# A change to a kernel

A Trainium2 kernel in raw Bass. Each change is traced through the code before it is run; then its result is given, and at the end why.

## The inputs

From the reference program:

~~~python
kernel_name = 'mk_recurrent_d2_jaxref_r8_f7e1cc'
~~~

The reference program's inputs, by name, type and shape:

~~~text
L0_attn_x: float32 [4, 256, 256]
L0_attn_Wq: float32 [256, 256]
L0_attn_Wk: float32 [256, 256]
L0_attn_Wv: float32 [256, 256]
L0_attn_Wo: float32 [256, 256]
L0_ffn_router_weight: float32 [16, 256]
L0_ffn_router_bias: float32 [16]
L0_ffn_gate_up_proj: float32 [16, 256, 512]
L0_ffn_gate_up_proj_bias: float32 [16, 512]
L0_ffn_down_proj: float32 [16, 256, 256]
L0_ffn_down_proj_bias: float32 [16, 256]
L1_attn_Wqk: float32 [256, 256]
L1_attn_bqk: float32 [256]
L1_attn_Wv: float32 [256, 256]
L1_attn_bv: float32 [256]
L1_attn_Wu: float32 [256, 256]
L1_attn_bu: float32 [256]
L1_attn_Wo: float32 [256, 256]
L1_attn_bo: float32 [256]
L1_attn_ln_g: float32 [256]
L1_attn_ln_b: float32 [256]
L1_ffn_router_w: float32 [256, 32]
L1_ffn_w_gate: float32 [32, 256, 96]
L1_ffn_w_up: float32 [32, 256, 96]
L1_ffn_w_down: float32 [32, 96, 256]
L1_ffn_ws_gate: float32 [256, 512]
L1_ffn_ws_up: float32 [256, 512]
L1_ffn_ws_down: float32 [512, 256]
~~~

## The kernel

This version passes the check below. Parts that the changes do not touch are left out, as marked.

~~~python
import concourse.bass as bass
from concourse import mybir
from contextlib import ExitStack
P = 128
D = 256
KD = D // P
TOK = 1024
NTT = TOK // P
TOPK = 4
HEADS, DH = 16, 16
BATCH, SEQ = 4, 256
HALF = 8
MASKED = 1.0e30
E0, F0 = 16, 256
# ... lines 15 to 21 left out
NT0, NT1 = tiles_needed(E0), tiles_needed(E1)
C_ID, C_IOTA, C_TOK, C_MASK, C_TRI, C_BD, C_COS, C_SIN, C_PMOD, C_END = (
    0, 128, 256, 264, 392, 520, 648, 712, 776, 777)
def constants():
# ... lines 26 to 28 left out
    c[:, C_ID:C_ID + P] = p == f
    c[:, C_IOTA:C_IOTA + P] = f
    c[:, C_TOK:C_TOK + NTT] = p + P * np.arange(NTT)[None, :]
    c[:, C_MASK:C_MASK + P] = np.where(f > p, MASKED, 0.0)
    c[:, C_TRI:C_TRI + P] = p < f
# ... lines 34 to 45 left out
def build_program(nc, x, consts, wqkv0, wo0, wr0, rb0, gub0, dnb0, gu0, dn0,
                  wqvu1, b768, wo1, lnrow, bo1, wr1, gu1, dn1, wsgu, wsdn, out):
# ... lines 48 to 50 left out
    with ctx:
        def sb(name, shape, dt=f32):
            return ctx.enter_context(nc.sbuf_tensor(name, shape, dt))
        def sem(name):
            return ctx.enter_context(nc.semaphore(name))
        xn_dram = [nc.dram_tensor(f"xn_rows{n}", (TOK, D), f32, kind="Internal").ap() for n in (0, 1)]
        ys_dram = [nc.dram_tensor(f"sorted_rows{n}", (nt * P, D), f32, kind="Internal").ap()
                   for n, nt in ((0, NT0), (1, NT1))]
        cst = sb("cst", [P, C_END])
        ident = cst[:, C_ID:C_ID + P]
        iota = cst[:, C_IOTA:C_IOTA + P]
        tokid = cst[:, C_TOK:C_TOK + NTT]
        bdiag = cst[:, C_BD:C_BD + P]
        pmod = cst[:, C_PMOD:C_PMOD + 1]
        ident_bf = sb("ident_bf", [P, P], bf16)
        mask_bf = sb("mask_bf", [P, P], bf16)
        tri_bf = sb("tri_bf", [P, P], bf16)
        ones_bf = sb("ones_bf", [P, P], bf16)
        ones_e = sb("ones_e", [P, E1])
        big = sb("experts", [P, E0 * KD * 2 * F0 + E0 * KD * D])
        GU0 = E0 * KD * 2 * F0
        GU1 = E1 * KD * 2 * F1
        gu0_sb, dn0_sb = big[:, 0:GU0], big[:, GU0:]
# ... lines 74 to 82 left out
        wqkv_sb = sb("wqkv", [P, KD, 3 * D])
        wo0_sb = sb("wo0", [P, KD, D])
        b768_sb = sb("b768", [P, 3 * D])
        lnb_sb = sb("lnb", [P, D])
        wr0_sb = sb("wr0", [P, KD, E0])
        wr1_sb = sb("wr1", [P, KD, E1])
        rb0_sb = sb("rb0", [P, E0])
        gub_bf = sb("gub_bf", [96, 2 * F0], bf16)
        dnb_bf = sb("dnb_bf", [96, D], bf16)
        xr = sb("xr", [P, NTT, D])
# ... lines 93 to 139 left out
        gub_f, dnb_f, bsp = til[0:96, 0:512], til[0:96, 512:768], til[0:96, 768:1024].bitcast(bf16)
# ... lines 141 to 146 left out
        rstd = sb("rstd", [P, NTT])
        lgt = sb("lgt", [P, NTT * E1])
        top = sb("top", [P, NTT, 8])
        topi = sb("topi", [P, NTT, 8], u32)
        topf = sb("topf", [P, NTT, TOPK])
        wraw = sb("wraw", [P, NTT, TOPK])
        wsum = sb("wsum", [P, NTT])
        wtop = sb("wtop", [P, NTT, TOPK])
        mcnt = sb("mcnt", [P, NTT * E1], bf16)
        nti = sb("nti", [P, E1], i32)
        nts = sb("nts", [P, E1])
        enda = sb("enda", [P, E1])
        base = sb("base", [P, E1])
        slotf = sb("slotf", [P, NTT * TOPK])
        sloti = sb("sloti", [P, NTT * TOPK], i32)
        slotu = [sb(f"slotu{n}", [P, NTT * TOPK], u32) for n in (0, 1)]
        tq = sb("tq", [P, NTT * TOPK], i32)
        tqf = sb("tqf", [P, NTT * TOPK])
        smf = sb("smf", [P, NTT * TOPK])
        gidx = sb("gidx", [P, NT1], u32)
        wtile = sb("wtile", [P, NT1])
        texcol = sb("texcol", [P, 1])
        texi = sb("texi", [P, NT1], i32)
        selc = sb("selc", [96, NT0], bf16)
        idxs = sb("idxs", [P, 4], u32)
        idx4 = sb("idx4", [P, 2, TOPK], u32)
        stk = sb("stk", [P, 2, 2, SEQ])
        mxs = sb("mxs", [P, 4, 2])
# ... lines 175 to 182 stand in the diff
        s_pool = sem("pool_chain")
        s_dve = sem("dve_chain")
        s_out = sem("out_stored")
        class Layer:
            def __init__(self, n):
                self.n, self.E, self.F, self.NT = n, (E0, E1)[n], (F0, F1)[n], (NT0, NT1)[n]
                self.KF, self.FP = -(-self.F // P), min(self.F, P)
                self.xnT = (xnT0, xnT1)[n]
                self.wr = (wr0_sb, wr1_sb)[n]
                self.ve_ready = sem(f"variances{n}")
                self.sd_ready = sem(f"deviations{n}")
                self.xn_ready = sem(f"xn_ready{n}")
                self.xn_stored = sem(f"xn_stored{n}")
                self.xT_done = sem(f"xnT_done{n}")
                self.xnT_ready = sem(f"xnT_ready{n}")
                self.qkv_done = sem(f"projected{n}")
                self.qkv_read = sem(f"projected_read{n}")
                self.logits_done = sem(f"logits_done{n}")
                self.wexp_in = sem(f"top_logits{n}")
                self.wexp_out = sem(f"top_exps{n}")
                self.m_ready = sem(f"choices{n}")
                self.rank_done = sem(f"ranks_done{n}")
                self.tex_ready = sem(f"tile_experts{n}")
                self.tex_rows = sem(f"tile_experts_everywhere{n}")
                self.eq_ready = sem(f"onehots_equal{n}")
                self.ab_ready = sem(f"onehots_ready{n}")
                self.ab_used = sem(f"onehots_used{n}")
                self.idx_ready = sem(f"tile_lists_ready{n}")
# ... lines 211 to 234 left out
        (s_rope, s_hl, s_hi, s_vst, s_stkT, s_stk, s_sc, s_mx, s_exp, s_pT, s_pTr, s_pv, s_otr, s_oa, s_rec, s_on,
         s_oT, s_oTr, s_wo, s_s, s_fp, s_f, s_fe, s_sil) = map(sem, (
# ... lines 237 to 243 left out
        s_bn1, s_a1n, s_rowm, s_qe, s_f1, s_gate1 = map(sem, (
            "stats1_ready", "a1_gated", "rows_gated", "q_exp", "routed_sum", "gate1_ready"))
        s_z, s_e, s_row1, s_qT1, s_qT1r, s_kv, s_kvr, s_o1, s_a1, s_a1T, s_a1Tr, s_wo1, s_s1, s_shd, s_shsig, s_shr, s_sdn = map(sem, (
# ... lines 247 to 252 left out
        def run_steps(eng, total, body, first, rounds, stages):
            def step(u, g):
                for lag, every, work in stages:
                    v = u - lag
                    if v % every or (g is None and not 0 <= v < total):
                        continue
                    count = body // every
                    if g is None:
                        work(v // every, v // every % count)
                    else:
                        assert 0 <= v and v + body * (rounds - 1) < total
                        work(g * count + v // every, v // every % count)
            lags = [lag for lag, _, _ in stages]
            for u in range(min(lags), first):
                step(u, None)
            with eng.Fori(0, rounds) as g:
                for c in range(body):
                    step(first + c, g)
            for u in range(first + body * rounds, total + max(lags)):
                step(u, None)
        def run_tiles(eng, s, stages, rows=()):
            def slot4(work):
                return lambda t, j: work(t, j % 4)
            body = 8 if s.n else 4
            tile_stages = [(lag, every, slot4(work)) for lag, every, work in stages]
            run_steps(eng, s.NT, body, 8, (s.NT - 8) // body, tile_stages + (list(rows) if s.n else []))
        def run_heads(eng, stages):
            run_steps(eng, BATCH * HEADS, HEADS, 12, BATCH - 1, stages)
# ... lines 281 to 298 stand in the diff
                    sp.dma_start(xn_dram[s.n][i * P:(i + 1) * P, :], xn[:, i, :]).then_inc(s.xn_stored, 16)
            def store_tiles(s):
                rows = ys_dram[s.n].rearrange("(t p) d -> t p d", p=P)
                with sp.Fori(0, s.NT // 4) as g:
                    for j in range(4):
                        t = g * 4 + j
# ... lines 305 to 310 stand in the diff
            sp.wait_ge(L[0].y_done, NT0)
            for c in range(8):
                sp.wait_ge(s_f, c + 1)
                e = slice(c * 4, c * 4 + 4)
                sp.dma_start(gu1_sb.rearrange("p (e n) -> p e n", e=E1)[:, e, :], gu1[:, e, :]).then_inc(s_w1, 16)
                sp.dma_start(dn1_sb.rearrange("p (e n) -> p e n", e=E1)[:, e, :], dn1[:, e, :]).then_inc(s_w1, 16)
            sp.dma_start(wsgu_sb, wsgu).then_inc(s_tab1, 16)
            sp.dma_start(wsdn_sb, wsdn).then_inc(s_tab1, 16)
            sp.dma_start(wo1_sb, wo1).then_inc(s_tab1, 16)
            sp.dma_start(lng_sb, lnrow[0:1, :].partition_broadcast(P)).then_inc(s_tab1, 16)
            sp.dma_start(bo1_sb, bo1.partition_broadcast(P)).then_inc(s_tab1, 16)
            store_xn(L[1])
            store_tiles(L[1])
            for i in range(NTT):
                sp.wait_ge(L[1].g_done, i + 1)
                sp.dma_start(out[i * P:(i + 1) * P, :], xr[:, i, :]).then_inc(s_out, 16)
            sp.wait_ge(s_out, 16 * NTT)
        @block.gpsimd
        def _(po):
            chain = [0]
            def link(ins):
                chain[0] += 1
                ins.then_inc(s_pool, 1)
                po.wait_ge(s_pool, chain[0])
            held = po.alloc_register("held")
            po.reg_mov(held, 0)
            def here():
                po.reg_add(held, held, 0)
            def onehots(s):
                for i in range(NTT):
                    po.wait_ge(s.eq_ready, i + 1)
                    eq = eq4[:, i % 2, :, 0:s.NT]
                    po.tensor_tensor(bmat[:, i % 2, :, s.NT:2 * s.NT], eq, wtop[:, i, :].unsqueeze(2).broadcast_to([P, TOPK, s.NT]), ALU.mult)
                    po.tensor_tensor(bmat[:, i % 2, :, 0:s.NT], eq, tokid[:, i:i + 1].unsqueeze(2).broadcast_to([P, TOPK, s.NT]), ALU.mult)\
# ... lines 345 to 373 left out
                    four(g + 1 + 2 * mixed)
            def rotate(i, tt, n):
                ct, st = (cst[:, c + 2 * DH * tt:c + 2 * DH * (tt + 1)].rearrange("p (w d) -> p w d", w=2) for c in (C_COS, C_SIN))
                raw = qk_raw[:, bass.ds(i, 1), :].rearrange("p o (w h d) -> p (o w) h d", w=2, d=DH)
                half = DH // 2
                def wide(a, lo, hi):
                    return a[:, :, lo:hi].unsqueeze(2).broadcast_to([P, 2, HEADS, hi - lo])
                po.tensor_tensor(rtmp[:, :, :, 0:half], raw[:, :, :, half:DH], wide(st, 0, half), ALU.mult).then_inc(s_rst, 1)
                po.tensor_tensor(rtmp[:, :, :, half:DH], raw[:, :, :, 0:half], wide(st, half, DH), ALU.mult).then_inc(s_rst, 1)
                po.wait_ge(s_rst, n * 3 + 2)
                here()
                po.tensor_tensor(raw, raw, wide(ct, 0, DH), ALU.mult).then_inc(s_rst, 1)
                po.wait_ge(s_rst, n * 3 + 3)
                here()
                po.tensor_tensor(raw, raw, rtmp[:, :, :, :], ALU.add).then_inc(s_rope, 1)
                po.wait_ge(s_rope, n + 1)
                here()
            def gather_back(s, i, j):
                po.tensor_copy(idx4[:, j, :], slotu[s.n][:, bass.ds(i * TOPK, TOPK)]).then_inc(s.icol4, 1)
                po.wait_ge(s.icol4, i + 1)
                here()
                for k in range(TOPK):
                    po.indirect_dma_start(cg[:, j, k, :], None, ys_dram[s.n],
                                          bass.IndirectOffsetOnAxis(ap=idx4[:, j, k:k + 1], axis=0))\
                      .then_inc(s.cg_full[j], 16)
            def tiles_stored(s):
                for j in range(4):
                    po.wait_ge(s.y_stored[j], 16 * (s.NT // 4))
# ... lines 402 to 414 stand in the diff
            def one(shape):
                a = ones_e[:, 0:1]
                for _ in shape[2:]:
                    a = a.unsqueeze(1)
                return a.broadcast_to(shape)
            def split(b, j):
                if not isinstance(b, int):
                    po.wait_ge(s_stkT, b * 8 + 4 * j - 4)
                    here()
                raw = [qk_raw[:, bass.ds(b * 2 + tt, 1), :].rearrange("p o (w h d) -> p (o w) h d", w=2, d=DH)
                       [:, :, HALF * j:HALF * (j + 1), :] for tt in range(2)]
                def places(tt, w, part):
                    a = parts[j][:, tt, w, :, :]
                    if w == 0:
                        return a.rearrange("p h (r c d) -> p h r c d", r=2, c=2)[:, :, :, part, :]
                    return a.rearrange("p h (c r d) -> p h c r d", r=2, c=2)[:, :, part, :, :]
                def twice(a):
                    return a.unsqueeze(2).broadcast_to([P, HALF, 2, DH])
                for tt in range(2):
                    for w in range(2):
                        po.tensor_tensor(places(tt, w, 0).bitcast(f32r), twice(raw[tt][:, w, :, :]), one([P, HALF, 2, DH]), ALU.mult)\
                          .then_inc(s_hi, 1)
                po.wait_ge(s_hi, b * 8 + 4 * j + 4)
                here()
                for tt in range(2):
                    for w in range(2):
                        ins = po.tensor_tensor(places(tt, w, 1).bitcast(f32r), twice(raw[tt][:, w, :, :]),
                                               places(tt, w, 0), ALU.subtract)
                ins.then_inc(s_hl, 1)
            def values(b, j):
# ... lines 445 to 447 left out
                po.tensor_tensor(vst[:, j, :, :, 0:DH], v_rows[:, bass.ds(b * 2, 2), HALF * DH * j:HALF * DH * (j + 1)]
                                 .rearrange("p t (h d) -> p t h d", d=DH), one([P, 2, HALF, DH]), ALU.mult).then_inc(s_vst, 1)
# ... lines 450 to 473 left out
                fetch(b, 0)
                fetch(b, 1)
                values(b, 1)
                split(b + 1, 0)
                total(b, 0)
                values(b + 1, 0)
                split(b + 1, 1)
                total(b, 1)
            b = BATCH - 1
            fetch(b, 0)
            fetch(b, 1)
            values(b, 1)
            total(b, 0)
            total(b, 1)
            onehots(L[1])
            gather_tiles(L[1])
            tiles_stored(L[1])
            gather_back(L[1], 0, 0)
            for i in range(NTT):
                j = i % 2
                if i + 1 < NTT:
                    gather_back(L[1], i + 1, 1 - j)
                po.wait_ge(L[1].cg_full[j], 64 * (i // 2 + 1))
                po.tensor_tensor(csum.rearrange("p (k n) -> p k n", k=2), cg[:, j, 0:2, :], cg[:, j, 2:4, :], ALU.add)\
                  .then_inc(L[1].cg_read, 1)
                po.wait_ge(L[1].cg_read, i + 1)
                po.tensor_tensor(f1r[:, i, :], csum[:, 0:D], csum[:, D:2 * D], ALU.add).then_inc(s_f1, 1)
# ... lines 501 to 511 stand in the diff
                for i in range(NTT):
                    ac.wait_ge(s.xT_done, i + 1)
                    ac.activation(s.xnT[:, :, i * P:(i + 1) * P],
                                  ps[:, i % 2, 0:D].rearrange("p (k t) -> p k t", k=KD), ACT.Copy)\
                      .then_inc(s.xnT_ready, 1)
            def top_exp(s):
                ac.wait_ge(s.wexp_in, 1)
                ac.activation(wraw[:, :, :], wraw[:, :, :], ACT.Exp).then_inc(s.wexp_out, 1)
            def tiles(s):
                ac.wait_ge(s.idx_ready, 1)
                def turn(t, j):
                    ac.wait_ge(s.xgT_done, t + 1)
                    if not isinstance(t, int) or t >= 2:
                        ac.wait_ge(s.gu_done, t - 1)
                    ac.activation(xgT[:, j % 2, :, :], ps[:, j % 2, 0:D].rearrange("p (k t) -> p k t", k=KD), ACT.Copy)\
                      .then_inc(s.xgT_ready, 1)
                def gate(t, j):
                    if s.n == 0:
                        ac.wait_ge(s.g_ready, t + 1)
                        ac.activation(sig[:, j % 2, 0:s.F], gbuf[:, j % 2, :], ACT.Sigmoid, scale=ALPHA)\
                          .then_inc(s.sig_ready, 1)
                    else:
                        ac.wait_ge(s.gu_done, t + 1)
                        if not isinstance(t, int) or t >= 2:
                            ac.wait_ge(s.h_ready, t - 1)
                        ac.activation(sig[:, j % 2, 0:s.F], ps[:, 2 + j % 2, 0:s.F], ACT.Sigmoid)\
                          .then_inc(s.sig_ready, 1)
# ... lines 539 to 567 left out
            def probs(h, j):
# ... lines 569 to 571 left out
                for tt, cols in ((0, slice(0, P)), (1, slice(P, 3 * P))):
# ... lines 573 to 615 left out
            ac.activation(sd[:, :], sd[:, :], ACT.Sqrt).then_inc(L[1].sd_ready, 1)
# ... lines 617 to 621 left out
                    ac.wait_ge(s_wo1, i - 1)
                ac.activation(a1T[:, i % 2, :, :], ps[:, 6 + i % 2, 0:D].rearrange("p (k t) -> p k t", k=KD), ACT.Copy)\
                  .then_inc(s_a1Tr, 1)
                ac.wait_ge(L[1].f_ready, i + 1)
                if i >= 2:
                    ac.wait_ge(s_gate1, i - 1)
                ac.activation(fsig[:, i % 2, :], f1r[:, i, :], ACT.Sigmoid).then_inc(L[1].fsig_ready, 1)
        @block.tensor
        def _(pe):
            now = [pe.alloc_register(f"expert_now{j}") for j in range(4)]
            before = [pe.alloc_register(f"expert_before{j}") for j in range(4)]
            def turn_and_route(s):
                pe.wait_ge(s_cst, 16)
                pe.wait_ge(s_wr if s.n == 0 else s_small1, 32 if s.n == 0 else 48)
                for i in range(NTT + 1):
                    if i < NTT:
                        pe.wait_ge(s.xn_ready, i + 1)
                        if i >= 2:
                            pe.wait_ge(s.xnT_ready, i - 1)
                        for k in range(KD):
                            mm = pe.transpose(ps[:, i % 2, k * P:(k + 1) * P], xn[:, i, k * P:(k + 1) * P], ident)
                        mm.then_inc(s.xT_done, 1)
                    if i >= 1:
                        pe.wait_ge(s.xnT_ready, i)
                        for k in range(KD):
                            mm = pe.matmul(ps[:, 2, (i - 1) * s.E:i * s.E], s.xnT[:, k, (i - 1) * P:i * P],
                                           s.wr[:, k, :], start=(k == 0), stop=(k == KD - 1))
                mm.then_inc(s.logits_done, 1)
# ... lines 650 to 656 stand in the diff
                    pe.wait_ge(s.qkv_read, (i - 1) * (2 if s.n == 0 else 1))
                b0 = 4 + 2 * (i % 2)
                for n0, n1 in ((0, 512), (512, 768)):
                    for k in range(KD):
                        mm = pe.matmul(psf[:, b0 * 512 + n0:b0 * 512 + n1], s.xnT[:, k, i * P:(i + 1) * P],
                                       wqkv_sb[:, k, n0:n1], start=(k == 0), stop=(k == KD - 1))
                mm.then_inc(s.qkv_done, 1)
            def rank(s):
                pe.wait_ge(s.m_ready, 1)
                pe.wait_ge(s_cbf, 4)
                cnt = mcnt[:, 0:NTT * s.E].rearrange("p (t e) -> p t e", e=s.E)
                out3 = ps[:, 3, 0:NTT * s.E].rearrange("p (t e) -> p t e", e=s.E)
                pe.matmul(out3, tri_bf[:, :], cnt, start=True, stop=False)
                for j in range(NTT - 1):
                    n = NTT - 1 - j
                    pe.matmul(out3[:, j + 1:NTT, :], ones_bf[:, :], cnt[:, j, :].unsqueeze(1).broadcast_to([P, n, s.E]),
                              start=False, stop=(j == NTT - 2))
                for j in range(NTT):
                    mm = pe.matmul(ps[:, 3, 256:256 + s.E], ones_bf[:, :], cnt[:, j, :], start=(j == 0), stop=(j == NTT - 1))
                mm.then_inc(s.rank_done, 1)
            def tile_experts(s):
                pe.wait_ge(s.tex_ready, 1)
                pe.matmul(ps[:, 3, 384:384 + P], texcol[:, :].broadcast_to([P, P]), ident, start=True, stop=True).then_inc(s.tex_rows, 1)
            def place(s, i):
                pe.wait_ge(s.ab_ready, i + 1)
                for k in range(TOPK):
                    mm = pe.matmul(ps[:, 2, 0:2 * s.NT], amat[:, i % 2, k, :], bmat[:, i % 2, k, 0:2 * s.NT],
                                   start=(i == 0 and k == 0), stop=(i == NTT - 1 and k == TOPK - 1))
                mm.then_inc(s.ab_used, 1)
            def tiles(s):
                pe.wait_ge(s.idx_ready, 1)
                pe.wait_ge(s.qkv_read, NTT * (2 if s.n == 0 else 1))
                if s.n == 0:
                    pe.wait_ge(s_w0, 128)
                    pe.wait_ge(s_bsp, 1)
                else:
                    pe.wait_ge(s_w1, 256)
                    pe.wait_ge(s_tab1, 80)
                gu, dn = ((gu0_sb, dn0_sb), (gu1_sb, dn1_sb))[s.n]
# ... lines 696 to 707 left out
                def up(t, j):
# ... lines 709 to 712 left out
                    if s.n == 0:
                        pe.matmul(ps[:, b0, 0:w], selc[:, bass.ds(t, 1)].broadcast_to([96, P]), gub_bf[:, :],
# ... lines 715 to 725 left out
                        mm = pe.transpose(ps[0:s.FP, 4 + j % 2, k * P:(k + 1) * P], hbuf[:, j % 2, k * s.FP:(k + 1) * s.FP], ident)
                    mm.then_inc(s.hT_done, 1)
                def down(t, j):
                    e = pe.snap((now if j == 0 else before)[j], min_val=0, max_val=s.E - 1)
                    if not isinstance(t, int) or t >= 2:
                        pe.wait_ge(s.y_ready, t - 1)
                    if s.n == 0:
                        pe.matmul(ps[:, 6 + j % 2, 0:D], selc[:, bass.ds(t, 1)].broadcast_to([96, P]), dnb_bf[:, :],
                                  start=True, stop=False)
                    pe.wait_ge(s.hT_ready, t + 1)
                    for k in range(s.KF):
                        mm = pe.matmul(ps[:, 6 + j % 2, 0:D], hT[0:s.FP, j % 2, k, :],
                                       dn[0:s.FP, bass.ds(e * (s.KF * D) + k * D, D)],
                                       start=(s.n == 1 and k == 0), stop=(k == s.KF - 1))
                    mm.then_inc(s.y_done, 1)
                run_tiles(pe, s, [(0, 1, turn), (1, 1, up), (0, 4, experts), (2, 1, turn_h), (3, 1, down)])
            turn_and_route(L[0])
            project(L[0], 0)
            project(L[0], 1)
            rank(L[0])
            for i in range(2, 5):
                project(L[0], i)
            tile_experts(L[0])
            for i in range(NTT):
                place(L[0], i)
                if i == 3:
                    project(L[0], 5)
            for i in (6, 7):
# ... lines 754 to 759 stand in the diff
            def turn_stack(n, j):
                if not isinstance(n, int) or n >= 1:
                    pe.wait_ge(s_stk, n)
                half, h = j // 4, 2 * (j % 4)
                for tt in range(2):
                    q, k = (parts[half][:, tt, w, h:h + 2, :].rearrange("p h n -> p (h n)") for w in range(2))
                    pe.transpose(ps[:, 0, tt * P:(tt + 1) * P], q, ident)
                    mm = pe.transpose(ps[:, 0, SEQ + tt * P:SEQ + (tt + 1) * P], k, ident)
                mm.then_inc(s_stkT, 1)
            def stack_in(n, j):
                pe.wait_ge(s_stk, n + 1)
            def scores(h, j):
                if not isinstance(h, int) or h >= 2:
                    pe.wait_ge(s_exp, h - 1)
                bank = ps[:, 1 + j % 2, :]
                rows = slice(64 * (j % 2), 64 * (j % 2) + 64)
                q, k = (stk[rows, j // 2 % 2, w, :].bitcast(f32r) for w in range(2))
                pe.matmul(bank[:, 0:P], q[:, 0:P], k[:, 0:P], start=True, stop=False)
                pe.matmul(bank[:, 0:P], ident_bf[:, :], mask_bf[:, :], start=False, stop=True)
                pe.matmul(bank[:, P:3 * P], q[:, P:2 * P], k[:, :], start=True, stop=False)
                pe.matmul(bank[:, 2 * P:3 * P], ident_bf[:, :], mask_bf[:, :], start=False, stop=True).then_inc(s_sc, 1)
            def turn_probs(h, j):
                if isinstance(h, int) and h >= BATCH * HEADS - 2:
                    pe.wait_ge(s_exp, h + 1)
                for n in range(3):
                    mm = pe.transpose(ps[:, 3 + j % 2, n * P:(n + 1) * P], pr[:, j % 2, n * P:(n + 1) * P], ident)
                mm.then_inc(s_pT, 1)
# ... lines 787 to 811 left out
            def project0(b, j):
                pe.wait_ge(s_oTr, b * 2 + 2)
                for tt in range(2):
                    for k in range(KD):
                        mm = pe.matmul(ps[:, 7, tt * D:(tt + 1) * D], oTs[:, k, tt * P:(tt + 1) * P], wo0_sb[:, k, :],
# ... lines 817 to 886 left out
                    queries(b - 1)
            shared_up(1)
            for i in range(NTT + 1):
                if i < NTT:
                    shared_down(i)
                    pe.wait_ge(s_a1n, i + 1)
                    if i >= 2:
                        pe.wait_ge(s_a1Tr, i - 1)
                    for k in range(KD):
                        mm = pe.transpose(ps[:, 6 + i % 2, k * P:(k + 1) * P], a1r[:, i, k * P:(k + 1) * P], ident)
                    mm.then_inc(s_a1T, 1)
                if i >= 1:
                    pe.wait_ge(s_a1Tr, i)
                    if i == 1:
                        pe.wait_ge(s_shr, 8)
                    if i >= 3:
                        pe.wait_ge(s_s1, i - 2)
                    for k in range(KD):
                        mm = pe.matmul(ps[:, (i - 1) % 2, 0:D], a1T[:, (i - 1) % 2, k, :], wo1_sb[:, k, :],
                                       start=(k == 0), stop=(k == KD - 1))
                    mm.then_inc(s_wo1, 1)
        @block.vector
        def _(ve):
            chain = [0]
            def link(ins):
                chain[0] += 1
                ins.then_inc(s_dve, 1)
                ve.wait_ge(s_dve, chain[0])
# ... lines 915 to 926 stand in the diff
                    ve.tensor_scalar(xn[:, i, :], xr[:, i, :], mv[:, i, 0:1], rstd[:, i:i + 1], ALU.subtract, ALU.mult)\
                      .then_inc(s.xn_ready, 1)
            def route(s):
                E, NT = s.E, s.NT
# ... lines 931 to 936 stand in the diff
                    link(ve.tensor_tensor(lg, out_l, rb0_sb[:, :].unsqueeze(1).broadcast_to([P, NTT, E]), ALU.add))
                else:
                    link(ve.tensor_copy(lg, out_l))
                for i in range(NTT):
                    ins = ve.max(top[:, i, :], lg[:, i, :])
                link(ins)
                ve.tensor_tensor(wraw[:, :, :], top[:, :, 0:TOPK], top[:, :, 0:1].broadcast_to([P, NTT, TOPK]), ALU.subtract)\
                  .then_inc(s.wexp_in, 1)
                for i in range(NTT):
                    ins = ve.max_index(topi[:, i, :], top[:, i, :], lg[:, i, :])
                link(ins)
                link(ve.tensor_copy(topf[:, :, :], topi[:, :, 0:TOPK]))
                oh2 = oh[:, 0:NTT * TOPK * E].rearrange("p (n e) -> p n e", e=E)
                link(ve.tensor_tensor(oh2, iota[:, 0:E].unsqueeze(1).broadcast_to([P, NTT * TOPK, E]),
                                      topf[:, :, :].rearrange("p t k -> p (t k)").unsqueeze(2).broadcast_to([P, NTT * TOPK, E]),
                                      ALU.is_equal))
                with nc.allow_low_precision("zeros and ones: a token's four experts differ"):
                    ve.tensor_reduce(mcnt[:, 0:NTT * E].rearrange("p (t e) -> p t e", e=E), ohv.rearrange("p t k e -> p t e k"),
                                     AX.X, ALU.add).then_inc(s.m_ready, 1)
                ve.wait_ge(s.wexp_out, 1)
                link(ve.tensor_reduce(wsum[:, :], wraw[:, :, :], AX.X, ALU.add))
                link(ve.reciprocal(wsum[:, :], wsum[:, :]))
                link(ve.tensor_tensor(wtop[:, :, :], wraw[:, :, :], wsum[:, :].unsqueeze(2).broadcast_to([P, NTT, TOPK]), ALU.mult))
                ve.wait_ge(s.rank_done, 1)
                link(ve.tensor_scalar(nti[:, 0:E], ps[:, 3, 256:256 + E], float(P - 1), None, ALU.add))
                link(ve.tensor_scalar(nti[:, 0:E], nti[:, 0:E], 7, 7, ALU.arith_shift_right, ALU.logical_shift_left))
                link(ve.tensor_copy(nts[:, 0:E], nti[:, 0:E]))
                link(ve.tensor_tensor_scan(enda[:, 0:E], ones_e[:, 0:E], nts[:, 0:E], 0.0, ALU.mult, ALU.add))
                link(ve.tensor_tensor(base[:, 0:E], enda[:, 0:E], nts[:, 0:E], ALU.subtract))
                link(ve.tensor_tensor(lg, ps[:, 3, 0:NTT * E].rearrange("p (t e) -> p t e", e=E),
                                      base[:, 0:E].unsqueeze(1).broadcast_to([P, NTT, E]), ALU.add))
                link(ve.tensor_tensor(s4, ohv, lg.unsqueeze(2).broadcast_to([P, NTT, TOPK, E]), ALU.mult))
# ... lines 969 to 975 left out
                link(ve.tensor_scalar(nts[:, 0:E], enda[:, 0:E], 1.0 / P, tokid[:, 0:1], ALU.mult, ALU.is_le))
                link(ve.tensor_reduce(texcol[:, :], nts[:, 0:E], AX.X, ALU.add))
                ve.tensor_scalar(texcol[:, :], texcol[:, :], float(E - 1), None, ALU.min).then_inc(s.tex_ready, 1)
                for i in range(NTT):
                    if i >= 2:
                        ve.wait_ge(s.ab_used, i - 1)
                    pick = slice(i * TOPK, (i + 1) * TOPK)
                    ve.tensor_tensor(amat[:, i % 2, :, :], iota.unsqueeze(1).broadcast_to([P, TOPK, P]),
                                     smf[:, pick].unsqueeze(2).broadcast_to([P, TOPK, P]), ALU.is_equal)
                    ve.tensor_tensor(eq4[:, i % 2, :, 0:NT], iota[:, 0:NT].unsqueeze(1).broadcast_to([P, TOPK, NT]),
                                     tqf[:, pick].unsqueeze(2).broadcast_to([P, TOPK, NT]), ALU.is_equal).then_inc(s.eq_ready, 1)
# ... lines 987 to 993 left out
            def tiles(s):
                F = s.F
                def gate(t, j):
                    ve.wait_ge(s.gu_done, t + 1)
                    g, u = ps[:, 2 + j % 2, 0:F], ps[:, 2 + j % 2, F:2 * F]
                    if s.n == 0:
# ... lines 1000 to 1002 left out
                        ve.scalar_tensor_tensor(out=ubuf[:, j % 2, :], in0=ubuf[:, j % 2, :], scalar=1.0, in1=gbuf[:, j % 2, :],
                                                op0=ALU.add, op1=ALU.mult).then_inc(s.h1_ready, 1)
                        ve.wait_ge(s.h1_ready, t + 1)
                        ve.wait_ge(s.sig_ready, t + 1)
                    else:
                        ve.wait_ge(s.sig_ready, t + 1)
                        ve.tensor_tensor(gbuf[:, j % 2, 0:F], sig[:, j % 2, 0:F], g, ALU.mult).then_inc(s.h1_ready, 1)
                        ve.wait_ge(s.h1_ready, t + 1)
                    if not isinstance(t, int) or t >= 2:
                        ve.wait_ge(s.hT_done, t - 1)
                    if s.n == 0:
                        ve.tensor_tensor(hbuf[:, j % 2, :], ubuf[:, j % 2, :], sig[:, j % 2, :], ALU.mult).then_inc(s.h_ready, 1)
                    else:
                        ve.tensor_tensor(hbuf[:, j % 2, 0:F], gbuf[:, j % 2, 0:F], u, ALU.mult).then_inc(s.h_ready, 1)
                def turned(t, j):
                    ve.wait_ge(s.hT_done, t + 1)
                    if not isinstance(t, int) or t >= 2:
                        ve.wait_ge(s.y_done, t - 1)
                    ve.tensor_copy(hT[0:s.FP, j % 2, 0:s.KF, :],
                                   ps[0:s.FP, 4 + j % 2, 0:s.KF * P].rearrange("p (k t) -> p k t", t=P)).then_inc(s.hT_ready, 1)
                def row_bias(w):
                    def work(i, j):
                        row = rows1[:, w, bass.ds(i, 1), :].rearrange("p o n -> p (o n)")
                        ve.tensor_tensor(row, row, b768_sb[:, w * D:(w + 1) * D], ALU.add).then_inc(s_z, 1)
                    return work
                def row_silu(i, j):
                    ve.wait_ge(s_e, i + 1)
                    vu = rows1[:, 1:3, bass.ds(i, 1), :].rearrange("p w o n -> p (w o) n")
                    ve.tensor_tensor(vu, vu, rowsig, ALU.mult).then_inc(s_rowm, 1)
                if s.n == 1:
# ... lines 1033 to 1045 stand in the diff
            def smallest(h, j):
                ve.wait_ge(s_sc, h + 1)
                for tt, cols in ((0, slice(0, P)), (1, slice(P, 3 * P))):
                    ve.tensor_reduce(mxs[:, j % 4, tt:tt + 1], ps[:, 1 + j % 2, cols], AX.X, ALU.min).then_inc(s_mx, 1)
            def probs_turned(h, j):
                ve.wait_ge(s_pT, h + 1)
                ve.tensor_copy(prT[:, j % 2, :], ps[:, 3 + j % 2, 0:3 * P]).then_inc(s_pTr, 1)
            def attended(n, j):
                ve.wait_ge(s_pv, n + 2)
                ve.tensor_copy(otb, ps[:, 5 + j, :]).then_inc(s_otr, 1)
            def scale_rows(n, j):
                ve.wait_ge(s_oa, n + 1)
                o = ps[:, 7, :].rearrange("p (t h d) -> p t h d", t=2, d=32)
                ve.reciprocal(rec[:, :, :], o[:, :, :, DH]).then_inc(s_rec, 1)
                ve.wait_ge(s_rec, n + 1)
                ve.tensor_tensor(ost.rearrange("p t (h d) -> p t h d", d=DH), o[:, :, :, 0:DH],
                                 rec[:, :, :].unsqueeze(3).broadcast_to([P, 2, HALF, DH]), ALU.mult).then_inc(s_on, 1)
            def gate0(b, j):
                ve.wait_ge(s_fe, b + 1)
                ve.scalar_tensor_tensor(out=fsil, in0=ftanh, scalar=1.0, in1=fsum, op0=ALU.add, op1=ALU.mult).then_inc(s_sil, 1)
            def residual(b, j):
                ve.wait_ge(s_sil, b + 1)
                ve.wait_ge(s_wo, b + 1)
                ve.scalar_tensor_tensor(out=fsil, in0=fsil, scalar=0.5, in1=ps[:, 7, :].rearrange("p (t n) -> p t n", t=2),
                                        op0=ALU.mult, op1=ALU.mult).then_inc(s_s, 1)
                ve.wait_ge(s_s, b + 1)
                rows = xr[:, bass.ds(b * 2, 2), :]
                ve.tensor_tensor(rows, rows, fsil, ALU.add).then_inc(s_x1, 1)
            def row_stats(b, j):
                ve.wait_ge(s_x1, b + 1)
                for tt in range(2):
                    ve.bn_stats(bnst[:, bass.ds(b * 2 + tt, 1), :].rearrange("p o n -> p (o n)"),
                                xr[:, bass.ds(b * 2 + tt, 1), :].rearrange("p o n -> p (o n)")).then_inc(s_x1n, 1)
# ... lines 1079 to 1084 left out
            for b in range(BATCH):
                two = slice(2 * b, 2 * b + 2)
# ... lines 1087 to 1090 left out
            def shared(h, m):
                n = 4 * h + m
                ve.wait_ge(s_shsig, n + 1)
                link(ve.tensor_tensor(shs[:, n % 2, :], shs[:, n % 2, :], ps[:, n % 2, :], ALU.mult))
                ve.tensor_tensor(shg[:, h, m, :], shs[:, n % 2, :], ps[:, 2 + n % 2, :], ALU.mult).then_inc(s_shr, 1)
            for m in range(4):
                shared(0, m)
            for b in range(BATCH + 1):
                if b < BATCH:
# ... lines 1100 to 1102 left out
                    ve.tensor_tensor(kvb[:, b % 2, :, :], ps[:, 6 + b % 2, 0:D].rearrange("p (g n) -> p g n", g=2),
                                     bdiag.unsqueeze(1).broadcast_to([P, 2, P]), ALU.mult).then_inc(s_kvr, 1)
# ... lines 1105 to 1115 left out
            link(ve.reciprocal(rstd[:, :], sd[:, :]))
            def norm_gate(i):
                link(ve.tensor_scalar(a1r[:, i, :], a1r[:, i, :], mv[:, i, 0:1], rstd[:, i:i + 1], ALU.subtract, ALU.mult))
                link(ve.tensor_tensor(a1r[:, i, :], a1r[:, i, :], lng_sb, ALU.mult))
                link(ve.tensor_tensor(a1r[:, i, :], a1r[:, i, :], lnb_sb[:, :], ALU.add))
                ve.tensor_tensor(a1r[:, i, :], a1r[:, i, :], u1r[:, i, :], ALU.mult).then_inc(s_a1n, 1)
# ... lines 1122 to 1124 left out
            for i in range(NTT + 2):
# ... lines 1126 to 1131 left out
                if 1 <= i <= NTT:
                    ve.wait_ge(L[1].fsig_ready, i)
                    ve.tensor_tensor(f1r[:, i - 1, :], f1r[:, i - 1, :], fsig[:, (i - 1) % 2, :], ALU.mult).then_inc(s_gate1, 1)
                if i >= 2:
# ... lines 1136 to 1141 left out
                    link(ve.tensor_tensor(row, row, f1r[:, q, :], ALU.mult))
                    ve.tensor_tensor(xr[:, q, :], xr[:, q, :], row, ALU.add).then_inc(L[1].g_done, 1)
def kernel(**inputs):
# ... lines 1145 to 1148 left out
    def rows(w):
# ... lines 1150 to 1156 left out
    arrays = dict(
        x=a["L0_attn_x"].reshape(TOK, D),
        consts=constants(),
        wqkv0=rows(np.concatenate([a["L0_attn_Wq"].T, a["L0_attn_Wk"].T, a["L0_attn_Wv"].T], axis=1)),
        wo0=rows(a["L0_attn_Wo"].T),
        wr0=rows(a["L0_ffn_router_weight"].T),
        rb0=a["L0_ffn_router_bias"].reshape(1, E0),
        gub0=apart(a["L0_ffn_gate_up_proj_bias"]),
        dnb0=a["L0_ffn_down_proj_bias"],
        gu0=experts(apart(a["L0_ffn_gate_up_proj"])),
        dn0=experts(a["L0_ffn_down_proj"]),
        wqvu1=rows(np.concatenate([a["L1_attn_Wqk"], a["L1_attn_Wv"], a["L1_attn_Wu"]], axis=1)),
        b768=np.concatenate([a["L1_attn_bqk"], a["L1_attn_bv"], a["L1_attn_bu"]]).reshape(1, 3 * D),
        wo1=rows(a["L1_attn_Wo"]),
        lnrow=np.stack([a["L1_attn_ln_g"], a["L1_attn_ln_b"]]),
        bo1=a["L1_attn_bo"].reshape(1, D),
        wr1=rows(a["L1_ffn_router_w"]),
        gu1=experts(np.concatenate([a["L1_ffn_w_gate"], a["L1_ffn_w_up"]], axis=-1)),
        dn1=experts(a["L1_ffn_w_down"]),
        wsgu=rows(np.concatenate([a["L1_ffn_ws_gate"], a["L1_ffn_ws_up"]], axis=1)),
        wsdn=rows(a["L1_ffn_ws_down"]),
# ... lines 1178 to 1185 left out
~~~

## The check

Each version is built for the chip and then run in the instruction-level simulator with its race detector on. The run must end, and the outputs must be finite and agree with the reference within bounds. A version can fail by a data race, a semaphore race, a deadlock, NaN or inf, wrong values, a read of memory that it has not written, or a refusal by the build. The simulator fills memory that was never written with NaN and refuses most reads of bytes that still belong to an earlier tile.

## Change 1, to the kernel above

~~~diff
--- before.py
+++ after.py
@@ -175,8 +175,8 @@
         rec = sb("rec", [P, 2, HALF])
         ps = ctx.enter_context(nc.psum_tensor("ps", [P, 8, 512], f32))
         psf = ps[:, :, :].rearrange("p b n -> p (b n)")
-        s_cst, s_x, s_wr, s_bias, s_wqkv, s_w0, s_w1, s_wqvu1, s_small1, s_tab1 = map(sem, (
-            "cst_in", "x_in", "wr_in", "bias_in", "wqkv_in", "experts0_in", "experts1_in", "wqvu1_in",
+        s_cst, s_x, s_wr, s_bias, s_wqkv, s_wo0, s_w0, s_w1, s_wqvu1, s_small1, s_tab1 = map(sem, (
+            "cst_in", "x_in", "wr_in", "bias_in", "wqkv_in", "wo_in", "experts0_in", "experts1_in", "wqvu1_in",
             "small1_in", "tables1_in"))
         s_cbf = sem("casts_done")
         s_bsp = sem("bias_split_done")
@@ -281,18 +281,22 @@
         block = ctx.enter_context(nc.Block())
         @block.sync
         def _(sp):
-            sp.dma_start(xr[:, :, :], x.rearrange("(t p) d -> p t d", p=P)).then_inc(s_x, 16)
+            x_rows = x.rearrange("(t p) d -> p t d", p=P)
+            for t in (slice(0, 4), slice(4, 8)):
+                sp.dma_start(xr[:, t, :], x_rows[:, t, :]).then_inc(s_x, 16)
             sp.dma_start(cst[:, :], consts).then_inc(s_cst, 16)
             sp.dma_start(wr0_sb[:, :, :], wr0).then_inc(s_wr, 16)
             sp.dma_start(rb0_sb[:, :], rb0.partition_broadcast(P)).then_inc(s_wr, 16)
-            sp.dma_start(wqkv_sb[:, :, :], wqkv0).then_inc(s_wqkv, 16)
-            sp.dma_start(wo0_sb[:, :, :], wo0).then_inc(s_wqkv, 16)
             for j in range(3):
                 sp.dma_start(gub_f[32 * j:32 * j + E0, :], gub0).then_inc(s_bias, 16)
                 sp.dma_start(dnb_f[32 * j:32 * j + E0, :], dnb0).then_inc(s_bias, 16)
-            sp.dma_start(wr1_sb[:, :, :], wr1).then_inc(s_small1, 16)
-            sp.dma_start(b768_sb[:, :], b768.partition_broadcast(P)).then_inc(s_small1, 16)
-            sp.dma_start(lnb_sb[:, :], lnrow[1:2, :].partition_broadcast(P)).then_inc(s_small1, 16)
+            sp.dma_start(wqkv_sb[:, :, :], wqkv0).then_inc(s_wqkv, 16)
+            def load_experts0(c):
+                e = slice(c * 4, c * 4 + 4)
+                sp.dma_start(gu0_sb.rearrange("p (e n) -> p e n", e=E0)[:, e, :], gu0[:, e, :]).then_inc(s_w0, 16)
+                sp.dma_start(dn0_sb.rearrange("p (e n) -> p e n", e=E0)[:, e, :], dn0[:, e, :]).then_inc(s_w0, 16)
+            load_experts0(0)
+            load_experts0(1)
             def store_xn(s):
                 for i in range(NTT):
                     sp.wait_ge(s.xn_ready, i + 1)
@@ -305,6 +309,12 @@
                         sp.wait_ge(s.y_ready, t + 1)
                         sp.dma_start(rows[t], ybuf[:, j, :]).then_inc(s.y_stored[j], 16)
             store_xn(L[0])
+            load_experts0(2)
+            load_experts0(3)
+            sp.dma_start(wo0_sb[:, :, :], wo0).then_inc(s_wo0, 16)
+            sp.dma_start(wr1_sb[:, :, :], wr1).then_inc(s_small1, 16)
+            sp.dma_start(b768_sb[:, :], b768.partition_broadcast(P)).then_inc(s_small1, 16)
+            sp.dma_start(lnb_sb[:, :], lnrow[1:2, :].partition_broadcast(P)).then_inc(s_small1, 16)
             sp.wait_ge(L[0].qkv_done, NTT)
             sp.dma_start(wqkv_sb[:, :, :], wqvu1).then_inc(s_wqvu1, 16)
             store_tiles(L[0])
@@ -402,13 +412,14 @@
             link(po.memset(gub_bf[:, :], 0.0))
             link(po.memset(dnb_bf[:, :], 0.0))
             po.wait_ge(s_bias, 96)
+            po.wait_ge(s_dve, 1)
             for full, part, n in ((gub_f, gub_bf, 2 * F0), (dnb_f, dnb_bf, D)):
                 for j in range(3):
                     rows = slice(32 * j, 32 * j + E0)
                     for m in range(j):
-                        link(po.tensor_copy(bsp[rows, 0:n], full[rows, :]))
+                        link(po.tensor_tensor(bsp[rows, 0:n], full[rows, :], ones_e[rows, 0:1].broadcast_to([E0, n]), ALU.mult))
                         link(po.tensor_tensor(full[rows, :], full[rows, :], bsp[rows, 0:n], ALU.subtract))
-                    link(po.tensor_copy(part[rows, :], full[rows, :]))
+                    link(po.tensor_tensor(part[rows, :], full[rows, :], ones_e[rows, 0:1].broadcast_to([E0, n]), ALU.mult))
             po.engine_nop().then_inc(s_bsp, 1)
             onehots(L[0])
             gather_tiles(L[0])
@@ -501,11 +512,8 @@
                 po.wait_ge(s_f1, i + 1)
         @block.scalar
         def _(ac):
-            ac.wait_ge(s_x, 16)
-            for c in range(4):
-                e = slice(c * 4, c * 4 + 4)
-                ac.dma_start(gu0_sb.rearrange("p (e n) -> p e n", e=E0)[:, e, :], gu0[:, e, :]).then_inc(s_w0, 16)
-                ac.dma_start(dn0_sb.rearrange("p (e n) -> p e n", e=E0)[:, e, :], dn0[:, e, :]).then_inc(s_w0, 16)
+            ac.wait_ge(s_dve, 1)
+            ac.activation(rstd[:, 0:1], ones_e[:, 0:1], ACT.Sqrt)
             def norm_and_turn(s):
                 ac.wait_ge(s.ve_ready, 1)
                 ac.activation(sd[:, :], sd[:, :], ACT.Sqrt).then_inc(s.sd_ready, 1)
@@ -650,7 +658,7 @@
             def project(s, i):
                 if i == 0:
                     if s.n == 0:
-                        pe.wait_ge(s_wqkv, 32)
+                        pe.wait_ge(s_wqkv, 16)
                     else:
                         pe.wait_ge(s_wqvu1, 16)
                 if i >= 2:
@@ -754,6 +762,7 @@
                 project(L[0], i)
             tiles(L[0])
             pe.wait_ge(L[0].y_ready, NT0)
+            pe.wait_ge(s_wo0, 16)
             pe.sem_inc(s_pv, 1)
             def stack_ready(n, j):
                 pe.wait_ge(s_hl, n + 1)
@@ -915,12 +924,18 @@
             def normalise(s):
                 if s.n == 0:
                     for i in range(NTT):
+                        if i % 4 == 0:
+                            ve.wait_ge(s_x, 16 * (i // 4 + 1))
                         ins = ve.bn_stats(bnst[:, i, :], xr[:, i, :])
                     link(ins)
                 for i in range(NTT):
                     ins = ve.bn_aggr(mv[:, i, :], bnst[:, i, :])
                 link(ins)
                 ve.tensor_scalar(sd[:, :], mv[:, :, 1], EPS, None, ALU.add).then_inc(s.ve_ready, 1)
+                if s.n == 0:
+                    ve.wait_ge(s_cst, 16)
+                    for dst, c in ((ident_bf, C_ID), (mask_bf, C_MASK), (tri_bf, C_TRI)):
+                        ve.tensor_copy(dst[:, :], cst[:, c:c + P]).then_inc(s_cbf, 1)
                 ve.wait_ge(s.sd_ready, 1)
                 link(ve.reciprocal(rstd[:, :], sd[:, :]))
                 for i in range(NTT):
@@ -931,6 +946,8 @@
                 lg = lgt[:, 0:NTT * E].rearrange("p (t e) -> p t e", e=E)
                 ohv = oh[:, 0:NTT * TOPK * E].rearrange("p (t k e) -> p t k e", t=NTT, e=E) if NTT * TOPK * E <= 1024 else None
                 s4 = sl4[:, 0:NTT * TOPK * E].rearrange("p (t k e) -> p t k e", t=NTT, e=E)
+                if s.n == 0:
+                    ve.wait_ge(s_wr, 32)
                 ve.wait_ge(s.logits_done, 1)
                 out_l = ps[:, 2, 0:NTT * E].rearrange("p (t e) -> p t e", e=E)
                 if s.n == 0:
@@ -1033,13 +1050,8 @@
                     ve.wait_ge(s.qkv_read, NTT)
                 run_tiles(ve, s, [(3, 1, turned), (1, 1, gate)],
                           [(0, 8, row_bias(0)), (1, 8, row_bias(1)), (2, 8, row_bias(2)), (5, 8, row_silu)])
+            link(ve.memset(ones_e[:, :], 1.0))
             ve.memset(ones_bf[:, :], 1.0).then_inc(s_cbf, 1)
-            link(ve.memset(ones_e[:, :], 1.0))
-            ve.wait_ge(s_cst, 16)
-            for dst, c in ((ident_bf, C_ID), (mask_bf, C_MASK), (tri_bf, C_TRI)):
-                ve.tensor_copy(dst[:, :], cst[:, c:c + P]).then_inc(s_cbf, 1)
-            ve.wait_ge(s_x, 16)
-            ve.wait_ge(s_wr, 32)
             normalise(L[0])
             route(L[0])
             tiles(L[0])
~~~

### Trace

1. The hunks in order:
 - Semaphores: new `s_wo0`.
 - Sync queue: x is loaded as two DMAs into `xr[:, 0:4]` and `xr[:, 4:8]`, both on `s_x`. `wo0` leaves this place, the biases move ahead of `wqkv`, and expert chunks 0 and 1 are loaded on `s_w0`.
 - Sync queue after `store_xn(L[0])`: chunks 2 and 3, `wo0` on `s_wo0`, and three small tables on `s_small1`.
 - Pool: a wait on `s_dve` for 1. Copies into `bsp` and `part` become multiplications by `ones_e`.
 - Scalar: the expert loads and the `s_x` wait go. A Sqrt writes `rstd[:, 0:1]`.
 - Tensor: the `s_wqkv` threshold goes from 32 to 16, and a wait on `s_wo0` is added.
 - Vector: `s_x` waits inside the statistics loop, casts after the variances, `s_wr` wait moved into `route`, and the `ones_e` memset first.

2. `s_wo0` has one producer, `sp.dma_start(wo0_sb[:, :, :], wo0).then_inc(s_wo0, 16)`. It has one visible wait, `pe.wait_ge(s_wo0, 16)`, ahead of `pe.sem_inc(s_pv, 1)`. `project0` reads `wo0_sb` later on the same queue. 16 is the full count of a single DMA, so this closes.

3. `s_wqkv` now has one DMA, so its full count is 16, and `pe.wait_ge(s_wqkv, 16)` matches it. The later overwrite by `wqvu1` still follows `sp.wait_ge(L[0].qkv_done, NTT)`. This closes.

4. The x load comes next. The sync engine issues, with no wait between them:
 `for t in (slice(0, 4), slice(4, 8)): sp.dma_start(xr[:, t, :], x_rows[:, t, :]).then_inc(s_x, 16)`.
 Call these X0 (tiles 0 to 3) and X1 (tiles 4 to 7). The reader is `if i % 4 == 0: ve.wait_ge(s_x, 16 * (i // 4 + 1))`. At i=0 the threshold is 16, at i=1, 2 and 3 there is no wait, at i=4 it is 32, and at i=7 there is no wait. At i=0, `ve.bn_stats(bnst[:, 0, :], xr[:, 0, :])` reads bytes that X0 alone writes.

5. Question: does a value of 16 on `s_x` mean that X0 has landed? Total increments are 32, so the wait for 32 at i=4 covers both. At threshold 16 both DMAs can be in flight. The Trainium skill's page on DMA states that a DMA's 16 comes as separate increments from engines that finish independently. It also states that with two DMAs in flight on one semaphore, a wait for the first one's count can be filled by early completions of the second.
 For example, 12 increments of X0 and 4 of X1 make 16 while four engines of X0 are still writing. The same issuing queue does not help, since that page says completion is not FIFO per issuing engine. No line separates X0 from X1: sync has no wait, and no second semaphore exists. The wait at i=0 can therefore be met by different increments, and the read of `xr[:, 0, :]` is not ordered after X0.

6. The printed code elsewhere gives a contrast. `s_wr` is waited at 32 of 32, `s_bias` at 96 of 96, `s_w0` at 128 of 128, `s_w1` at 256 of 256. `y_stored` and `cg_full` keep one semaphore per slot. An intermediate threshold over two unordered DMAs on one semaphore is new in this change.

7. Expert loads: four chunks with two DMAs each give 8 × 16 = 128, and `pe.wait_ge(s_w0, 128)` wants all. No intermediate wait is visible. Question: can sync stall before chunks 2 and 3? `store_xn(L[0])` needs `xn_ready`, which needs the statistics, `sd_ready` and `rstd`. None of these needs chunk 2 or 3. No cycle appears.

8. `s_small1` still takes 3 × 16 = 48, and the tensor engine waits for 48 in `turn_and_route(L[1])`. Its DMAs are issued before `sp.wait_ge(L[0].qkv_done, NTT)`, so the later layer is reached. This closes.

9. Pool: `ones_e[rows, 0:1].broadcast_to([E0, n])` is read after `po.wait_ge(s_dve, 1)`. The first `s_dve` increment belongs to `link(ve.memset(ones_e[:, :], 1.0))`, now the vector engine's first instruction, so the bytes exist. Every operand is in SBUF, starts at partition 0, 32 or 64 alike, and has shape [16, n]. A float32 value times 1 written to bfloat16 gives the same rounding purpose as the copy. `s_bias` at 96 is six DMAs, the full total.

10. Scalar: `ac.activation(rstd[:, 0:1], ones_e[:, 0:1], ACT.Sqrt)` waits on the same `s_dve` value. The vector engine writes `rstd` later, after `sd_ready`, which a later scalar instruction raises. The Trainium skill gives that engine a strict FIFO queue, and the increment comes from an instruction behind the write. The dummy value is overwritten by the reciprocal before any use. The `s_x` wait that left this engine guarded no visible scalar read of `xr`.

11. Casts: `ones_bf` and three copies still total 4 on `s_cbf`, and `rank` waits for 4. The copies follow `ve.wait_ge(s_cst, 16)`, a single DMA. The vector queue's reads of `iota` and `tokid` in `route` come after that wait. Scalar needs `ve_ready` only, which is raised before the casts, so no cycle forms.

12. `rb0_sb` is read in `route` after `ve.wait_ge(s_wr, 32)`, the full total of its two DMAs. The removed top-level wait is thus replaced before the first read.

13. Weighing: everything except `s_x` closes on printed lines. The fault is the partial wait of 16 over two concurrent DMAs that share `s_x`, at the vector engine's first `bn_stats`, very early in the run. The ambiguity lies in the semaphore itself, so the check on semaphores is expected to object first. The unordered read of `xr` is its consequence. Some doubt remains as to whether the detector treats DMAs from one queue as ordered, but the documented behaviour points to a semaphore race.

Verdict before the run: it fails with a semaphore race (chance of passing: 17 in 100).

### Result

The version failed with a semaphore race.

~~~text
SemaphoreRace: DVE (I-4400) waits for semaphore $101 x_in >= 16, which can be met by SP (I-52) (incremented it to 16) and also by SP (I-53) (incremented it to 32): on hardware the wait may pass after either.
~~~

## Trying a fix

Step 5 found this: I-52 and I-53 are X0 and X1, and DVE's I-4400 is the first wait on `x_in`, for 16. Each half needs its own count; `s_wo0` can carry X1, since `wo0` is issued only after `store_xn(L[0])`.

~~~diff
--- before.py
+++ after.py
@@ -283,6 +283,6 @@
         def _(sp):
             x_rows = x.rearrange("(t p) d -> p t d", p=P)
-            for t in (slice(0, 4), slice(4, 8)):
-                sp.dma_start(xr[:, t, :], x_rows[:, t, :]).then_inc(s_x, 16)
+            for t, landed in ((slice(0, 4), s_x), (slice(4, 8), s_wo0)):
+                sp.dma_start(xr[:, t, :], x_rows[:, t, :]).then_inc(landed, 16)
             sp.dma_start(cst[:, :], consts).then_inc(s_cst, 16)
             sp.dma_start(wr0_sb[:, :, :], wr0).then_inc(s_wr, 16)
@@ -763,5 +763,5 @@
             tiles(L[0])
             pe.wait_ge(L[0].y_ready, NT0)
-            pe.wait_ge(s_wo0, 16)
+            pe.wait_ge(s_wo0, 32)
             pe.sem_inc(s_pv, 1)
             def stack_ready(n, j):
@@ -926,5 +926,5 @@
                     for i in range(NTT):
                         if i % 4 == 0:
-                            ve.wait_ge(s_x, 16 * (i // 4 + 1))
+                            ve.wait_ge(s_x if i == 0 else s_wo0, 16)
                         ins = ve.bn_stats(bnst[:, i, :], xr[:, i, :])
                     link(ins)
~~~

`s_x` counts X0 alone. On `s_wo0` the wait for 16 at i=4 can be met by X1 only: `wo0` is issued after sync's waits on `xn_ready`, which the vector engine raises after that wait. The tensor engine waits for 32, the full total. No semaphore is added. The risk left is a second fault that the first one hid, in the early `rstd` write or a left-out reader. Chance of passing: 85 in 100.

The patched version passed the check.

The pass confirms that one semaphore for each half closes the race. The patch cures the fault and keeps both DMAs in flight and the early start on tiles 0 to 3. `s_wo0` now counts `wo0` as well as the second half of x, so its wait for 16 relies on `wo0` being issued after the waits in `store_xn(L[0])`. The patched version was not run on a chip.

## Why change 1 failed

The deciding rule is that a wait below the total of a semaphore raised by DMAs is safe only when every increment that it does not count is ordered after the wait, or after the increments that it counted. The Trainium skill's DMA page gives the hardware side: several DMA engines finish independently, so two DMAs in flight can fill a count together.

Before the change a single DMA loaded x, and the vector engine's wait for 16 was its full count.

On a chip, `bn_stats` could read rows of `xr` that have not landed. That page reports stale reads on trn2 from this pattern in another program; this kernel was not run on a chip.

The trace in hindsight. Step 5 decided the case, and step 4's thresholds agree with the message. Step 13 left open whether the detector treats two DMAs of one queue as ordered; the message settles that it does not for this wait.

In the patched version `s_wo0` has two producers, so the tensor engine's full count there is 32. Steps 2, 7 and 10 speak of visible lines only. The trace named no second fault, and the run of the patched version showed none.

To carry over. When one load is split into several DMAs so that a reader can start early, check each wait below the semaphore's total: if an increment that the wait does not count is ordered neither after the wait nor after the increments that it counts, the partial count does not say which DMA has landed.
